# A change to a kernel

A Trainium2 kernel in raw Bass. Each change is traced through the code before it is run; then its result is given, and at the end why.

## The inputs

From the reference program:

~~~python
kernel_name = 'mk_gnn_preln_d4_gnn_r8_2ea745'
~~~

The reference program's inputs, by name, type and shape:

~~~text
x: float32 [12500, 64]
src: int32 [212500]
dst: int32 [212500]
edge_attr_64: float32 [212500, 64]
edge_attr_8: float32 [212500, 8]
edge_type_8: int32 [212500]
L0_gnn_W1: float32 [128, 128]
L0_gnn_b1: float32 [128]
L0_gnn_W2: float32 [128, 128]
L0_gnn_b2: float32 [128]
L0_gnn_W3: float32 [128, 64]
L0_gnn_b3: float32 [64]
L1_gnn_edge_matrix: float32 [8, 4096]
L1_gnn_w_ih: float32 [192, 64]
L1_gnn_w_hh: float32 [192, 64]
L1_gnn_b_ih: float32 [192]
L1_gnn_b_hh: float32 [192]
L2_gnn_pp_W1: float32 [64, 64]
L2_gnn_pp_b1: float32 [64]
L2_gnn_pp_W2: float32 [64, 64]
L2_gnn_pp_b2: float32 [64]
L2_gnn_pi_W1: float32 [128, 64]
L2_gnn_pi_b1: float32 [64]
L2_gnn_pi_W2: float32 [64, 64]
L2_gnn_pi_b2: float32 [64]
L2_gnn_pi_W3: float32 [64, 512]
L2_gnn_ii_W1: float32 [64, 64]
L2_gnn_ii_b1: float32 [64]
L2_gnn_ii_W2: float32 [64, 64]
L2_gnn_ii_b2: float32 [64]
L3_gnn_W1_l: float32 [64, 128]
L3_gnn_b1: float32 [128]
L3_gnn_W1_r: float32 [64, 128]
L3_gnn_W2_l: float32 [128, 64]
L3_gnn_b2: float32 [64]
L3_gnn_W2_r: float32 [128, 64]
~~~

## The kernel

This version passes the check below. Parts that the changes do not touch are left out, as marked.

~~~python
import concourse.bass as bass
from concourse import mybir
from contextlib import ExitStack
F32 = mybir.dt.float32
I32 = mybir.dt.int32
BF16 = mybir.dt.bfloat16
FP16 = mybir.dt.float16
ALU = mybir.AluOpType
ACT = mybir.ActivationFunctionType
AX = mybir.AxisListType
P128 = 128
D = 64
H = 128
NT = 8
NBAS = 8
CE = 512
TL = CE // P128
W = 64
RING = 8
# ... lines 20 to 22 left out
GB = GN // P128
PB = 16
SN = 256
SB = SN // P128
WAIT_TURNS = 5
WN = 4
# ... lines 29 to 34 left out
BS = BD // SUB
# ... lines 36 to 39 left out
EPS = 1e-5
CLIP = 40.0
def build_gnn(nc, t, out, n_nodes, chunks, np_nodes):
    NP, CH = np_nodes, chunks
    ITERS = CH // RING
# ... lines 45 to 62 left out
    with ctx:
# ... lines 64 to 71 left out
        tab_u = dram("tab_u", [NP, D])
        tab_v = dram("tab_v", [NP, D])
# ... lines 74 to 117 left out
        stat = sb("stat", [P128, 4, SB])
# ... lines 119 to 151 left out
        def by_block(tile_):
            return tile_.rearrange("p (k c) -> p k c", k=SB)
# ... lines 154 to 158 left out
        next_h = by_block(node_mem(896, SB * D))
        square = by_block(node_mem(1024, SB * D))
        rows_out = by_block(node_mem(1152, SB * H))
        sum2 = node_mem(12 * CE, SN)
        square2 = by_block(node_mem(12 * CE + SN, SB * D))
# ... lines 164 to 195 left out
        def carve(width):
            first = free_at[0]
# ... lines 198 to 250 left out
        def bank(n):
            return ps[:, n * 512:(n + 1) * 512]
# ... lines 253 to 276 left out
        gru_of = Flow("gru", staged=1, turned=2, lifted=2, formed=3, shaped=3, mixed=2, ordered=20, normed=1, settled=1,
# ... lines 278 to 281 left out
        act_turn = sem("act_turn")
# ... lines 283 to 313 left out
        decoding = sem("decoding")
# ... lines 315 to 361 left out
        def done(g, it, u, back=0):
            return g + it * RING + (u + 1 + RING - back)
        def done2(g, it, u, back=0):
            return g + it * RP + (u + 1 + RP - back)
        def done2_of(n, g, it, u, step, back=0):
            return g * n + it * (RP * n) + (u * n + step + 1 + RP * n - back)
        def done_of(n, g, it, u, step, back=0):
            return g * n + it * (RING * n) + (u * n + step + 1 + RING * n - back)
        PARTS = [(b, min(b + PB, NB)) for b in range(0, NB, PB)]
# ... lines 371 to 380 left out
        def flow_value(flow, name, turn0, g, n=0):
            return (turn0 + g) * flow.adds[name] + (n + 1)
        def wait_flow(eng, flow, name, turn0, g, n=0):
            eng.wait_ge(flow.sems[name], flow_value(flow, name, turn0, g, n))
        def wait_free(eng, flow, turn0, g):
            eng.wait_ge(flow.sems["stored"], (turn0 + g) * flow.adds["stored"] + 16)
        def wait_flow_end(eng, turn, flow, P):
            eng.wait_ge(flow.sems["stored"], P * (SG * flow.adds["stored"]) + 16)
# ... lines 389 to 502 left out
        def _(sp):
# ... lines 504 to 511 left out
            for flow, dst, src in FIRST_STORED:
                sp.dma_start(dst, src).then_inc(flow.sems["stored"], 16)
# ... lines 514 to 523 left out
            def windows(e, rows, table, width, extra, used):
                wait_stores(sp, AFTER[e])
                with sp.Fori(0, P) as p:
# ... lines 527 to 529 left out
                    with sp.Fori(0, ITERS) as it:
                        base = bases_of(mybir.EngineType.SP, it * RING)
                        for u in range(RING):
# ... lines 533 to 537 left out
                            sp.dma_start(mov[rows, u % SL, :].bitcast(I32),
                                         t["dst_row"][:, bass.ds((it * RING + u) * CE, CE)].to_broadcast([D, CE])) \
                              .then_inc(win_loaded[u], 16)
                            sp.dma_start(win[rows, u % SL, 0:width], table[bass.ds(base[u], W), :]) \
# ... lines 542 to 551 left out
            windows(0, slice(D, P128), tab_g, H, [(mov[0:D], t["ea64_T"])], used0)
# ... lines 553 to 560 left out
            for j in range(NG):
                for k in range(GB):
                    rows = slice((j * GB + k) * (P128 * NT), (j * GB + k + 1) * (P128 * NT))
                    sp.wait_ge(msg_settled, j * GB + k + 1)
                    sp.dma_start(tab_msg[rows, :].rearrange("(p t) c -> p (t c)", t=NT), outs[:, k, :]) \
                      .then_inc(stored[k], 16)
            def store_rows(flow, g, turn0, tables, tile_):
                sp.wait_ge(flow.sems["settled"], flow_value(flow, "settled", turn0, g) + (flow is gru_of))
                sp.sem_inc(sp_turn, 1)
                for n, table in enumerate(tables):
                    sp.dma_start(table[bass.ds(g * SN, SN), :].rearrange("(k p) c -> p k c", p=P128),
                                 tile_(g)[:, :, n * D:(n + 1) * D]).then_inc(flow.sems["stored"], 16)
# ... lines 573 to 579 left out
            behind = WAIT_TURNS + 1
            with sp.Fori(0, P) as p:
                turn0 = sp.snap(p * SG)
                groups0 = sp.snap(p * (ITERS - 1))
# ... lines 584 to 588 left out
                def take_starts(g):
                    sp.wait_ge(slots_taken, groups0 + g + 1)
                    sp.sem_inc(sp_turn, 1)
                    sp.dma_start(st_i[:, 0:WN], start_tab[bass.ds(g * GW, GW), :]).then_inc(starts_in, 16)
                    sp.dma_start(st_i[:, WN:WN + 1], start_tab[bass.ds(g * GW + 1, GW), 0:1],
# ... lines 594 to 596 left out
                def load_slots(g, part):
                    firsts = nc.values_load_multi_w_load_instructions(
                        e0_list[:, part * FR:(part + 1) * FR], engines=[mybir.EngineType.SP], min_val=0, max_val=CH * CE,
                        skip_runtime_bounds_check_because="the list holds counts of edges")[1]
                    if part == GW // FR - 1:
                        list_starts(g + 1)
                    for n in range(FR):
                        k = part * FR + n
                        sp.dma_start(wsrc[k:k + 1, :], src_lin[0:1, bass.ds(firsts[n], P128)]).then_inc(slots_in, 16)
                def store_piece(it, m):
                    sp.wait_ge(moved_out, pieces0 + (it - 2) * (GW // 2) + (8 * m + 8 + 2))
                    sp.sem_inc(sp_turn, 1)
                    for part, cols in zip(adj, (slice(0, BC), slice(BC, NBS))):
                        sp.dma_start(part[bass.ds((it - 2) * (SN // SUB) + m, 1)].rearrange("a p b d -> p (a b) d"),
                                     staging[m % 2][:, cols, :]).then_inc(adj_out[m % 2], 16)
                def turn(it, load=True, pieces=True, first_piece=True, uv=True):
                    if load:
                        take_starts(it)
                    for part in range(GW // FR):
                        if load:
# ... lines 617 to 624 stand in the diff
                turn(0, pieces=False, first_piece=False, uv=False)
                turn(1, pieces=False, uv=False)
                with sp.Fori(2, behind) as it:
                    turn(it, uv=False)
                with sp.Fori(behind, ITERS - 1) as it:
                    turn(it)
                turn(ITERS - 1, load=False, first_piece=False)
                for n in range(ITERS - behind, SG):
                    store_rows(gru_of, n, turn0, [tab_u, tab_v], lambda g: rows_out)
# ... lines 634 to 636 left out
            wait_flow_end(sp, sp_turn, gru_of, P)
            with sp.Fori(0, P) as p:
# ... lines 639 to 642 left out
                def load_turn(it, with_nodes):
                    base = bases_of(mybir.EngineType.SP, it * RING)
                    for u in range(RP):
# ... lines 646 to 649 left out
                        for s in range(2):
                            n = it * RING + (u * 2 + s)
                            rows = slice(s * D, (s + 1) * D)
                            sp.dma_start(mov[rows, u, :].bitcast(I32),
                                         t["dst_row"][:, bass.ds(n * CE, CE)].to_broadcast([D, CE])) \
                              .then_inc(pair_loaded[u], 16)
                            sp.dma_start(win[rows, u, rows], tab_v[bass.ds(base[u * 2 + s], W), :]) \
# ... lines 657 to 659 left out
                        if with_nodes and u == 1:
                            store_rows(sum_of, it - (WAIT_TURNS + 3), turn0, [tab_h], h_rows)
# ... lines 662 to 665 left out
                for n in range(ITERS - (WAIT_TURNS + 3), SG):
                    store_rows(sum_of, n, turn0, [tab_h], h_rows)
            wait_flow_end(sp, sp_turn, sum_of, P)
            def load_a(s_, j, c):
                sp.wait_ge(a_used, a_number(s_, j, c) + 1)
                if not isinstance(j, int):
                    sp.sem_inc(sp_turn, 1)
                rows = slice(j * BS, (j + 1) * BS) if isinstance(j, int) else bass.ds(j * BS, BS)
                n = c // (LOADS_A // 2)
                sp.dma_start(a_buf(c), adj[n][rows, :, CUTS[c] - n * BC:CUTS[c + 1] - n * BC, :].rearrange("s p b d -> p s b d")) \
# ... lines 676 to 693 left out
        def _(pool):
# ... lines 695 to 736 left out
            with pool.Fori(0, P) as p:
                g = pool.snap(p * CH)
                first = pool.snap(p * ITERS)
                def load_piece(it):
                    pool.dma_start(piece, t["ea8_T"][:, bass.ds(it * PW, PW)]).then_inc(piece_in, 16)
                def split_piece(it):
                    pool.wait_ge(piece_in, (first + it) * 16 + 16)
                    pool.sem_inc(pool_turn, 1)
                    nc.gpsimd.tensor_copy(piece_parts[0], piece).then_inc(piece_order, 1)
                    pool.wait_ge(piece_order, (first + it) * 4 + 1)
                    nc.gpsimd.tensor_tensor(piece, piece, piece_parts[0], ALU.subtract).then_inc(piece_order, 1)
                    pool.wait_ge(piece_order, (first + it) * 4 + 2)
                    pool.sem_inc(pool_turn, 1)
                    nc.gpsimd.tensor_copy(piece_parts[1], piece).then_inc(piece_order, 1)
                    pool.wait_ge(piece_order, (first + it) * 4 + 3)
                    nc.gpsimd.tensor_tensor(piece_parts[2], piece, piece_parts[1], ALU.subtract).then_inc(piece_order, 1)
                    pool.wait_ge(piece_order, (first + it) * 4 + 4)
# ... lines 754 to 767 left out
                with pool.Fori(0, ITERS) as it:
# ... lines 769 to 774 left out
                    pool.wait_ge(parts_out, (first + it) * 48 + 48)
# ... lines 776 to 806 left out
            wait_flow_end(pool, pool_turn, gru_of, P)
# ... lines 808 to 813 left out
            def gather_rest(s_, table):
                with pool.Fori(0, P) as p:
                    first = pool.snap(p * CH)
                    with pool.Fori(0, RC) as c:
                        pool.wait_ge(rest_listed[s_], (first + c) * 2 + 1)
# ... lines 819 to 827 left out
            with pool.Fori(0, JB) as j:
                load_own(j)
                wait_flow(pool, conv_of, "settled", 0, of_group(j, 1))
# ... lines 831 to 834 left out
        def _(dve):
            for s_, n in ((idx_ready, RING), (selT_built, RING), (sel_built, RING),
                          (agg_added, RING), (hid1_ready, RING), (clipped2, RING),
                          (hid2_ready, RING), (z_done, NBAS * RP), (slots_taken, 1), (sum_order, 5), (gru_of.sems["settled"], 1), (rest_added[0], 1), (rest_added[1], 1)):
# ... lines 839 to 867 left out
            nc.vector.tensor_reduce(out=flag[:, TMP], in_=excess, axis=AX.X, op=ALU.max).then_inc(flagged, 1)
# ... lines 869 to 920 left out
            def set_windows(e, p):
# ... lines 922 to 932 left out
                if e == 2:
                    for s in range(2):
                        rows = slice(s * D, (s + 1) * D)
# ... lines 936 to 952 left out
            def edge_phase(e, make, pieces=None, side=None):
# ... lines 954 to 956 left out
                else:
                    dve.wait_ge(acc_cleared, P * ((e - 1) * SG))
                    dve.sem_inc(dve_turn, 1)
                    wait_flow_end(dve, dve_turn, gru_of, P)
# ... lines 961 to 1106 left out
            def norm_pair(i):
                blocks_i = slice(i * 2 * GB, (i + 1) * 2 * GB)
                rows, to = x[:, blocks_i, :], h[:, blocks_i, :]
                squares = ring_mem[:, 0:2 * GB * D].rearrange("p (k c) -> p k c", k=2 * GB)
                across = [P128, 2 * GB, D]
                total, var, root, step_ = (mean[:, n_ * 2 * GB:(n_ + 1) * 2 * GB] for n_ in range(4))
                order(nc.vector.tensor_reduce(out=total, in_=rows, axis=AX.X, op=ALU.add))
                order(nc.vector.scalar_tensor_tensor(out=to, in0=total.unsqueeze(2).to_broadcast(across),
                                                     scalar=-1.0 / D, in1=rows, op0=ALU.mult, op1=ALU.add))
                order(nc.vector.tensor_tensor(squares, to, to, ALU.mult))
                order(nc.vector.tensor_reduce(out=var, in_=squares, axis=AX.X, op=ALU.add))
                order(nc.vector.tensor_scalar(var, var, 1.0 / D, EPS, ALU.mult, ALU.add))
                order(nc.vector.tensor_scalar(root.bitcast(I32), var.bitcast(I32), 1, None, ALU.logical_shift_right))
                order(nc.vector.tensor_scalar(root.bitcast(I32), root.bitcast(I32), -1.0, float(0x5F3759DF),
                                              ALU.mult, ALU.add))
                for _ in range(3):
                    order(nc.vector.tensor_tensor(step_, var, root, ALU.mult))
                    order(nc.vector.scalar_tensor_tensor(out=step_, in0=step_, scalar=-0.5, in1=root,
                                                         op0=ALU.mult, op1=ALU.mult))
                    order(nc.vector.scalar_tensor_tensor(out=root, in0=step_, scalar=1.5, in1=root,
                                                         op0=ALU.add, op1=ALU.mult))
                nc.vector.scalar_tensor_tensor(out=to, in0=to, scalar=0.0, in1=root.unsqueeze(2).to_broadcast(across),
# ... lines 1129 to 1146 left out
            order(nc.vector.scalar_tensor_tensor(out=step_down, in0=dst_line[:, 1:EW + 1], scalar=0.0, in1=step_down,
                                                 op0=ALU.is_ge, op1=ALU.mult))
            order(nc.vector.tensor_reduce(out=flag[:, UNSORTED], in_=step_down, axis=AX.X, op=ALU.max))
            dve.wait_ge(counts_formed, 2)
            nc.vector.tensor_copy(starts_i, bank(1)[0:NB, 0:P128]).then_inc(laid_out, 1)
            def clear_sums(e, turn0, g):
                cols = acc[0:D, bass.ds(g * SN, SN)]
# ... lines 1154 to 1188 stand in the diff
                v = by_block(bank(1))
                def candidate(g):
                    wait_flow(dve, f, "shaped", t0_, g)
                    clear_sums(1, t0_, g)
                    nc.vector.tensor_tensor(cand, gates[:, :, 0:D], v[:, :, 3 * D:4 * D], ALU.mult) \
                        .then_inc(f.sems["mixed"], 1)
                    wait_flow(dve, f, "mixed", t0_, g)
# ... lines 1196 to 1218 stand in the diff
                def result(g):
                    wait_flow(dve, f, "formed", t0_, g)
                    clear_sums(2, t0_, g)
                    rows = x[:, bass.ds(g * SB, SB), :]
                    nc.vector.scalar_tensor_tensor(out=rows, in0=by_block(bank(7)[:, SN:SN + SB * D]),
                                                   scalar=flag[:, LAST], in1=rows, op0=ALU.mult, op1=ALU.add) \
# ... lines 1225 to 1266 stand in the diff
                    else:
                        dve.wait_ge(hot_built, hots0 + (it - 1) * GW)
                    nc.vector.tensor_copy(codes, bank(1)[:, 0:2 * GW]).then_inc(codes_here, 1)
                def build(u):
                    def hots(it):
                        if u == 0:
                            dve.wait_ge(codes_here, groups0 + it - 1)
# ... lines 1274 to 1283 stand in the diff
                order(nc.vector.tensor_copy(xp_part(q, 0), rows))
                order(nc.vector.tensor_tensor(rows, rows, xp_part(q, 0), ALU.subtract))
                order(nc.vector.tensor_copy(xp_part(q, 1), rows))
                nc.vector.tensor_tensor(xp_part(q, 2), rows, xp_part(q, 1), ALU.subtract).then_inc(split, 1)
            def rest_of_sums(s_, RC):
                order(nc.vector.memset(flag[:, AT], 0.0))
                with dve.Fori(0, P) as p:
                    set_windows(3 + s_, p)
                    first = dve.snap(p * CH)
                    with dve.Fori(0, RC) as c:
                        base = bases_of(mybir.EngineType.DVE, c, 1)
                        dve.wait_ge(rest_added[s_], first + c + 1)
                        nc.vector.tensor_scalar(idx[:, 0, :], src_i[:, bass.ds(c * TL, TL)], 0.0, None, ALU.add) \
                            .then_inc(rest_listed[s_], 1)
                        nc.vector.tensor_tensor(sel_r, rel[:, bass.ds(c * TL, TL)].unsqueeze(2).to_broadcast([P128, TL, W]),
                                                iota_w[:, :].unsqueeze(1).to_broadcast([P128, TL, W]), ALU.is_equal) \
                            .then_inc(rest_listed[s_], 1)
                        dve.wait_ge(rest_summed[s_], first + c + 1)
# ... lines 1302 to 1304 left out
            def sum_block(s_, j, even):
                n0 = 5 * JB * s_
                def after(n):
                    dve.wait_ge(sum_order, 5 * j + (n0 + 5 + n))
# ... lines 1309 to 1311 left out
                after(1)
                nc.vector.tensor_tensor(sum_b, sum_b, bank(6 + even)[0:D, :], ALU.add).then_inc(sum_order, 1)
                after(2)
                nc.vector.tensor_tensor(sum_b, sum_b, bank(4 + even)[0:D, :], ALU.add).then_inc(sum_order, 1)
                after(3)
# ... lines 1317 to 1319 left out
                after(4)
                nc.vector.tensor_scalar(cols, cols, flag[0:D, KEEP], None, ALU.mult).then_inc(sum_order, 1)
            def hidden(j, half_):
                f, g = conv_of, of_group(j, half_)
                left = by_block(bank(1)[:, 0:SB * H])
# ... lines 1325 to 1330 left out
            def rows_q(j, half_):
                f, g = conv_of, of_group(j, half_)
                q = by_block(bank(3)[:, 0:SB * H])
                wait_flow(dve, f, "formed", 0, g, 1)
                wait_free(dve, f, 0, g)
                nc.vector.tensor_copy(rows_o, q[:, :, 0:D]).then_inc(f.sems["ordered"], 1)
                rows = x[:, bass.ds(g * SB, SB), :]
                nc.vector.tensor_tensor(rows, rows, q[:, :, D:2 * D], ALU.add)
# ... lines 1339 to 1345 left out
                nc.vector.tensor_tensor(q_three[:, :, 2 * D:3 * D], left_q, q_three[:, :, D:2 * D], ALU.subtract) \
                    .then_inc(f.sems["settled"], 1)
            def result(j, half_):
# ... lines 1349 to 1356 left out
                ins.then_inc(f.sems["settled"], 1)
            edge_phase(1, plain(1, row_i), gru_pieces, adjacency)
            order(nc.vector.tensor_tensor(flag[:, SPILLS], flag[:, UNSORTED], flag[:, IS_BAD], ALU.max))
            nc.vector.scalar_tensor_tensor(out=flag[0:GW, SPILLS], in0=most, scalar=float(P128), in1=flag[0:GW, SPILLS],
# ... lines 1361 to 1391 left out
        def _(act):
# ... lines 1393 to 1397 left out
            for name, first, last in ((x_ahead, 0, ahead), (x_loaded, ahead, NB))[:1 + (ahead < NB)]:
                act.dma_start(x[:, first:last, :],
                              t["x"][first * P128:last * P128, :].rearrange("(b p) c -> p b c", p=P128)).then_inc(name, 16)
            act.preload_act_table_set("sqrt_and_others")
            def square(q):
                part = slice(*PARTS[q])
                act.wait_ge(first_centred, q + 1)
                nc.scalar.activation(squares_nb[:, part], h[:, part], ACT.Square).then_inc(first_squared, 1)
            def root(q):
                part = slice(*PARTS[q])
# ... lines 1408 to 1410 left out
            def lift_first(j):
# ... lines 1412 to 1414 left out
                nc.scalar.activation(hT[0:D, j % 2, :], bank(j % 2)[0:D, :], ACT.Copy).then_inc(first_lifted, 1)
            def copy_rows(j):
# ... lines 1417 to 1419 left out
                nc.scalar.activation(outs[:, j % GB, :], bank(2 + j % GB), ACT.Copy).then_inc(act_copied, 1)
            act.wait_ge(consts, N_CONSTS)
            for q in range(min(2, len(PARTS))):
                square(q)
            root(0)
            act.wait_ge(bias_rt, 48)
            for j in range(NG):
                q, n = j // GB, j % GB
                lift_first(j)
                if n == 0 and q + 2 < len(PARTS):
                    square(q + 2)
                if n == 1 and q + 1 < len(PARTS):
                    root(q + 1)
# ... lines 1433 to 1438 left out
            with act.Fori(0, P) as p:
# ... lines 1440 to 1456 left out
                def move(it, u, _):
                    act.wait_ge(hid_summed, done(g, it, u))
                    act.wait_ge(agg_done, done(g, it, u, 2))
                    nc.scalar.activation(moved[:, u % 2, :], bank(4 + u % 2)[:, 0:W], ACT.Copy).then_inc(hid_moved, 1)
                chunk_loop(act, [(6, move), (2, soften_size), (4, soften(clipped2, softened2, soft2))])
            def lift_rows(j):
                act.wait_ge(rows_turned, j + 1)
                nc.scalar.activation(hT[0:D, j % 2, :], bank(2 + j % 2)[0:D, :], ACT.Copy).then_inc(rows_lifted, 1)
            lift_rows(0)
            lift_rows(1)
            for j in range(NG):
                for k in range(GB):
                    act.wait_ge(msg_formed, j * GB + k + 1)
                    act.wait_ge(stored[k], j * 16 + stores_by("T1", k))
                    nc.scalar.activation(outs[:, k, :], bank(4 + k), ACT.Copy).then_inc(msg_settled, 1)
                if j + 2 < NG:
                    lift_rows(j + 2)
            for q in range(SRC_ROUNDS):
                act.wait_ge(src_turned, q + 1)
                cols = min(512, EW - q * 512)
                nc.scalar.activation(src_t[:, q * 512:q * 512 + cols], bank((2, 3, 0)[q % 3])[:, 0:cols], ACT.Copy) \
# ... lines 1478 to 1481 left out
            def take_sums(flow, ga, turn0, g, rows, to, with_h):
                chunks = g * RING + WAIT_TURNS * RING if not isinstance(g, int) or (g + WAIT_TURNS) * RING < CH else CH
                act.wait_ge(agg_added, ga + (chunks + RING))
                act.sem_inc(act_turn, 1)
                if with_h:
                    nc.scalar.activation(own_h, h[:, bass.ds(g * SB, SB), :], ACT.Copy)
                nc.scalar.activation(to[0:rows, :], acc[0:rows, bass.ds(g * SN, SN)], ACT.Copy) \
                    .then_inc(flow.sems["staged"], 1)
            def taken(flow, name, turn0, g):
                wait_flow(act, flow, name, turn0, g)
                act.sem_inc(act_turn, 1)
            def gru_chain(ga, turn0, g, move):
                f = gru_of
                move(0)
                take_sums(f, ga, turn0, g, D, own_sum, True)
                wait_flow(act, f, "turned", turn0, g)
                nc.scalar.activation(hT[0:D, 0, 0:SN], bank(0)[0:D, 0:SN], ACT.Copy).then_inc(f.sems["lifted"], 1)
# ... lines 1499 to 1516 stand in the diff
                turn0 = act.snap(p * SG)
                hots0 = act.snap(p * (WG * GW))
                stores0 = act.snap(p * (WG * 64))
                def move_windows(it):
                    def move(u):
                        for n in range(SW // 2):
                            i = u * (SW // 2) + n
                            m, at_ = i // 8, i % 8
                            act.wait_ge(hot_used, hots0 + (it - 2) * GW + (2 * i + 2 + HOTS))
                            act.sem_inc(act_turn, 1)
                            if at_ == 0:
                                act.wait_ge(adj_out[m % 2], stores0 + (it - 2) * 64 + (m // 2 * 32 + 16))
                                act.sem_inc(act_turn, 1)
                            pair_ = ps[:, (4 + i % 2 * 2) * 512:(6 + i % 2 * 2) * 512].rearrange("p (w c) -> p w c", w=2)
                            nc.scalar.activation(
                                staging[m % 2][:, :, at_ * 2 * WN:(at_ + 1) * 2 * WN].rearrange("p b (w d) -> p w b d", w=2),
                                pair_[:, :, 0:CW].rearrange("p w (b d) -> p w b d", d=WN), ACT.Copy).then_inc(moved_out, 1)
                    return move
                with act.Fori(2, WAIT_TURNS + 1) as it:
                    move = move_windows(it)
                    for u in range(RING):
                        move(u)
# ... lines 1539 to 1542 left out
            wait_adj(act, act_turn, P)
            act.preload_act_table_set("exp_and_others")
            with act.Fori(0, P) as p:
                g = act.snap(p * PAIRS)
                ga = act.snap((P * 2 + p) * CH)
                def move_inter(it, u, _):
                    act.wait_ge(inter_done, done2(g, it, u))
                    act.wait_ge(z_done, done2_of(NBAS, g, it, u, NBAS - 1, 2 * NBAS))
                    for s in range(2):
                        for h_ in range(2):
                            ins = nc.scalar.activation(inter[h_ * D:(h_ + 1) * D, u % 2, s, :],
                                                       bank(u % 2)[s * D:(s + 1) * D, :], ACT.Copy)
# ... lines 1555 to 1559 left out
                def move_tan(it, u, _):
                    act.wait_ge(tan_turned, done2(g, it, u))
                    act.wait_ge(agg_done, done(ga, it, 2 * u + 1, 4))
                    nc.scalar.activation(tan[:, u % 2], bank(5).rearrange("p (k c) -> p k c", k=TL), ACT.Copy) \
# ... lines 1564 to 1568 left out
            wait_flow_end(act, act_turn, sum_of, P)
            f = conv_of
            with act.Fori(0, SG2) as g:
                wait_flow(act, f, "turned", 0, g)
                nc.scalar.activation(hT[0:D, 0, 0:SN], bank(0)[0:D, 0:SN], ACT.Copy).then_inc(f.sems["lifted"], 1)
                wait_flow(act, f, "formed", 0, g)
                nc.scalar.activation(self_part, by_block(bank(1)[:, SB * H:2 * SB * H]), ACT.Copy) \
# ... lines 1576 to 1579 left out
                nc.scalar.activation(tT[:, 0, 0:SN], bank(2)[:, 0:SN], ACT.Copy).then_inc(f.sems["lifted"], 1)
                taken(conv_of, "settled", 0, g)
# ... lines 1582 to 1584 left out
            with act.Fori(0, SG2) as g:
                taken(out_of, "settled", 0, g)
# ... lines 1587 to 1589 left out
        def _(pe):
# ... lines 1591 to 1634 left out
            for flow, _, _ in FIRST_STORED:
                pe.wait_ge(flow.sems["stored"], 16)
# ... lines 1637 to 1734 left out
            def gru_pieces(turn0, groups0):
                f = gru_of
                def turn_own(g):
                    wait_flow(pe, f, "staged", turn0, g)
                    pe.sem_inc(pe_turn, 1)
                    pe.wait_ge(f.sems["settled"], (turn0 + g) + 1)
# ... lines 1741 to 1744 left out
                def gru(g):
                    wait_flow(pe, f, "lifted", turn0, g)
                    pe.wait_ge(codes_here, groups0 + (g + WAIT_TURNS) if not isinstance(g, int) or g + WAIT_TURNS < ITERS - 1
                               else groups0 + (ITERS - 1))
# ... lines 1749 to 1753 left out
                    last.then_inc(f.sems["formed"], 1)
                def turn_next(g):
                    wait_flow(pe, f, "normed", turn0, g)
                    pe.sem_inc(pe_turn, 1)
                    for k in range(SB):
                        last = nc.tensor.transpose(bank(0)[0:D, k * P128:(k + 1) * P128], next_h[:, k, :], ident[:, :])
                    last.then_inc(f.sems["turned"], 1)
                def pp1(g):
                    wait_flow(pe, f, "lifted", turn0, g, 1)
                    mm(bank(0)[0:D, SN:2 * SN], w_pp1[:, :], hT[0:D + 1, 1, 0:SN], start=True, stop=True) \
                        .then_inc(f.sems["formed"], 1)
                def rows_uv(g):
                    wait_flow(pe, f, "shaped", turn0, g, 2)
                    for k in range(SB):
# ... lines 1768 to 1774 stand in the diff
                pairs0 = pe.snap(p * (WG * GW // 2))
                def turn_codes(it):
                    pe.wait_ge(codes_laid, groups0 + it)
                    pe.sem_inc(pe_turn, 1)
                    for n, of in enumerate((lo_f, code_f)):
                        last = nc.tensor.transpose(bank(1)[:, n * GW:(n + 1) * GW], of, ident[0:GW, 0:GW])
                    last.then_inc(codes_turned, 1)
                def form(u):
                    def windows(it):
                        for w in range(u * SW, (u + 1) * SW):
                            pe.wait_ge(hot_built, hots0 + (it - 2) * GW + (w + 1))
                            if w % 2 == 0:
                                pe.wait_ge(moved_out, pairs0 + (it - 2) * (GW // 2) + (w // 2 + 1))
                            mm(bank(4 + w % 4)[:, 0:CW], hot_lo[w % HOTS], hot_hi[w % HOTS], start=True, stop=True) \
                                .then_inc(hot_used, 1)
# ... lines 1790 to 1796 stand in the diff
                ga = pe.snap((P * 2 + p) * CH)
                turn0 = pe.snap(p * SG)
                here = gathered_here(2, p)
                def inter_stage(it, u, _):
                    pe.wait_ge(selT_built, gs + it * RP + (u + 1 + RING))
                    pe.wait_ge(inter_moved, done2(g, it, u, 2))
# ... lines 1803 to 1839 left out
                def result2(g):
# ... lines 1841 to 1844 left out
                    last.then_inc(sum_of.sems["formed"], 1)
# ... lines 1846 to 1851 left out
            def turn_own(j, half_):
# ... lines 1853 to 1858 left out
            def conv1(j, half_):
# ... lines 1860 to 1868 left out
                last.then_inc(f.sems["formed"], 1)
# ... lines 1870 to 1876 left out
            def conv2(j, half_):
# ... lines 1878 to 1883 left out
                last.then_inc(f.sems["formed"], 1)
# ... lines 1885 to 1892 left out
            def sum_rest(s_, RC):
                with pe.Fori(0, P) as p:
                    first = pe.snap(p * CH)
                    with pe.Fori(0, RC) as c:
                        pe.wait_ge(rest_in[s_], (first + c) * (16 * TL) + 16 * TL)
                        pe.wait_ge(rest_listed[s_], (first + c) * 2 + 2)
# ... lines 1899 to 1942 left out
def lay_out(i, RNG=RING):
# ... lines 1944 to 1960 left out
    first = np.concatenate([a["dst"][::CE], np.zeros(chunks - len(a["dst"][::CE]), a["dst"].dtype)])
# ... lines 1962 to 1994 left out
~~~

## The check

Each version is built for the chip and then run in the instruction-level simulator with its race detector on. The run must end, and the outputs must be finite and agree with the reference within bounds. A version can fail by a data race, a semaphore race, a deadlock, NaN or inf, wrong values, a read of memory that it has not written, or a refusal by the build. The simulator fills memory that was never written with NaN and refuses most reads of bytes that still belong to an earlier tile.

## Change 1, to the kernel above

~~~diff
--- before.py
+++ after.py
@@ -617,8 +617,8 @@
                             load_slots(it, part)
                         if pieces and part in (0, 2, 4):
                             store_piece(it, part // 2 + 1)
-                        if uv and part == 5:
-                            store_rows(gru_of, it - behind, turn0, [tab_u, tab_v], lambda g: rows_out)
+                    if uv:
+                        store_rows(gru_of, it - behind, turn0, [tab_u, tab_v], lambda g: rows_out)
                     if first_piece:
                         store_piece(it + 1, 0)
                 list_starts(0)
@@ -1154,35 +1154,46 @@
                 nc.vector.tensor_scalar(cols, cols, flag[0:D, KEEP], None, ALU.mult).then_inc(acc_cleared, 1)
             def turn_base(e, p):
                 return dve.snap(p * SG)
-            def norm_group(flow, turn0, g, first, to, squares):
+            running = []
+            def advance():
+                if running and next(running[0], "over") == "over":
+                    running.pop()
+            def finish_running():
+                while running:
+                    advance()
+            def begin(chain):
+                finish_running()
+                running.append(chain)
+                advance()
+            def norm_group(flow, turn0, g, first, to, squares, done_as):
                 ordered = flow.sems["ordered"]
                 n = [first]
                 def after(ins):
                     ins.then_inc(ordered, 1)
+                    yield
                     dve.wait_ge(ordered, flow_value(flow, "ordered", turn0, g, n[0]))
                     n[0] += 1
                 rows = x[:, bass.ds(g * SB, SB), :]
                 small = [P128, SB, D]
                 dve.sem_inc(dve_turn, 1)
-                after(nc.vector.tensor_reduce(out=stat[:, 0, :], in_=rows, axis=AX.X, op=ALU.add))
-                after(nc.vector.scalar_tensor_tensor(out=to, in0=stat[:, 0, :].unsqueeze(2).to_broadcast(small),
-                                                     scalar=-1.0 / D, in1=rows, op0=ALU.mult, op1=ALU.add))
-                after(nc.vector.tensor_tensor(squares, to, to, ALU.mult))
-                after(nc.vector.tensor_reduce(out=stat[:, 1, :], in_=squares, axis=AX.X, op=ALU.add))
-                after(nc.vector.tensor_scalar(stat[:, 1, :], stat[:, 1, :], 1.0 / D, EPS, ALU.mult, ALU.add))
+                yield from after(nc.vector.tensor_reduce(out=stat[:, 0, :], in_=rows, axis=AX.X, op=ALU.add))
+                yield from after(nc.vector.scalar_tensor_tensor(out=to, in0=stat[:, 0, :].unsqueeze(2).to_broadcast(small),
+                                                                scalar=-1.0 / D, in1=rows, op0=ALU.mult, op1=ALU.add))
+                yield from after(nc.vector.tensor_tensor(squares, to, to, ALU.mult))
+                yield from after(nc.vector.tensor_reduce(out=stat[:, 1, :], in_=squares, axis=AX.X, op=ALU.add))
+                yield from after(nc.vector.tensor_scalar(stat[:, 1, :], stat[:, 1, :], 1.0 / D, EPS, ALU.mult, ALU.add))
                 var, root, step_ = (stat[:, n_, :] for n_ in (1, 2, 3))
-                after(nc.vector.tensor_scalar(root.bitcast(I32), var.bitcast(I32), 1, None, ALU.logical_shift_right))
-                after(nc.vector.tensor_scalar(root.bitcast(I32), root.bitcast(I32), -1.0, float(0x5F3759DF),
-                                              ALU.mult, ALU.add))
+                yield from after(nc.vector.tensor_scalar(root.bitcast(I32), var.bitcast(I32), 1, None, ALU.logical_shift_right))
+                yield from after(nc.vector.tensor_scalar(root.bitcast(I32), root.bitcast(I32), -1.0, float(0x5F3759DF),
+                                                         ALU.mult, ALU.add))
                 for _ in range(3):
-                    after(nc.vector.tensor_tensor(step_, var, root, ALU.mult))
-                    after(nc.vector.scalar_tensor_tensor(out=step_, in0=step_, scalar=-0.5, in1=root,
-                                                         op0=ALU.mult, op1=ALU.mult))
-                    after(nc.vector.scalar_tensor_tensor(out=root, in0=step_, scalar=1.5, in1=root,
-                                                         op0=ALU.add, op1=ALU.mult))
-                return nc.vector.scalar_tensor_tensor(out=to, in0=to, scalar=0.0,
-                                                      in1=root.unsqueeze(2).to_broadcast(small),
-                                                      op0=ALU.max, op1=ALU.mult)
+                    yield from after(nc.vector.tensor_tensor(step_, var, root, ALU.mult))
+                    yield from after(nc.vector.scalar_tensor_tensor(out=step_, in0=step_, scalar=-0.5, in1=root,
+                                                                    op0=ALU.mult, op1=ALU.mult))
+                    yield from after(nc.vector.scalar_tensor_tensor(out=root, in0=step_, scalar=1.5, in1=root,
+                                                                    op0=ALU.add, op1=ALU.mult))
+                nc.vector.scalar_tensor_tensor(out=to, in0=to, scalar=0.0, in1=root.unsqueeze(2).to_broadcast(small),
+                                               op0=ALU.max, op1=ALU.mult).then_inc(flow.sems[done_as], 1)
             def gru_pieces(p):
                 t0_ = turn_base(1, p)
                 f = gru_of
@@ -1196,23 +1207,25 @@
                     nc.vector.tensor_tensor(cand, cand, v[:, :, 2 * D:3 * D], ALU.add).then_inc(f.sems["mixed"], 1)
                 def update(g):
                     wait_flow(dve, f, "shaped", t0_, g, 1)
+                    begin(updating(g))
+                def updating(g):
                     nc.vector.tensor_tensor(delta, h[:, bass.ds(g * SB, SB), :], cand, ALU.subtract) \
                         .then_inc(f.sems["ordered"], 1)
+                    yield
                     wait_flow(dve, f, "ordered", t0_, g, 0)
                     nc.vector.tensor_tensor(delta, delta, gates[:, :, D:2 * D], ALU.mult).then_inc(f.sems["ordered"], 1)
+                    yield
                     wait_flow(dve, f, "ordered", t0_, g, 1)
                     nc.vector.tensor_tensor(delta, delta, cand, ALU.add).then_inc(f.sems["ordered"], 1)
+                    yield
                     wait_flow(dve, f, "ordered", t0_, g, 2)
                     rows = x[:, bass.ds(g * SB, SB), :]
                     nc.vector.scalar_tensor_tensor(out=rows, in0=delta, scalar=flag[:, LAST], in1=rows,
                                                    op0=ALU.mult, op1=ALU.add).then_inc(f.sems["ordered"], 1)
+                    yield
                     wait_flow(dve, f, "ordered", t0_, g, 3)
-                    norm_group(f, t0_, g, 4, next_h, square).then_inc(f.sems["normed"], 1)
-                def rows_uv(g):
-                    wait_flow(dve, f, "formed", t0_, g, 2)
-                    wait_free(dve, f, t0_, g)
-                    nc.vector.tensor_copy(rows_out, by_block(bank(0)[:, 0:SB * H])).then_inc(f.sems["settled"], 1)
-                return [(2, candidate), (3, update), (7, rows_uv)]
+                    yield from norm_group(f, t0_, g, 4, next_h, square, "normed")
+                return [(3, candidate), (4, update), (RING, lambda g: finish_running())]
             def sum_pieces(p):
                 t0_ = turn_base(2, p)
                 f = sum_of
@@ -1225,42 +1238,48 @@
                         .then_inc(f.sems["ordered"], 1)
                     wait_flow(dve, f, "ordered", t0_, g, 0)
                 def norm3(g):
-                    norm_group(f, t0_, g, 1, h[:, bass.ds(g * SB, SB), :], square2).then_inc(f.sems["settled"], 1)
+                    begin(norm_group(f, t0_, g, 1, h[:, bass.ds(g * SB, SB), :], square2, "settled"))
+                    finish_running()
                 return [(2, result), (3, norm3)]
             def adjacency(p):
                 groups0 = dve.snap(p * (ITERS - 1))
                 hots0 = dve.snap(p * (WG * GW))
                 def decode(it):
-                    def after(n):
-                        dve.wait_ge(decoding, (groups0 + it) * 6 + (n - 5))
                     dve.wait_ge(slots_in, (groups0 + it) * (16 * GW))
                     dve.sem_inc(dve_turn, 1)
                     dve.wait_ge(starts_in, (groups0 + it) * 32)
                     dve.sem_inc(dve_turn, 1)
+                    begin(decoding_of(it))
+                def decoding_of(it):
+                    def after(n):
+                        yield
+                        dve.wait_ge(decoding, (groups0 + it) * 6 + (n - 5))
                     nc.vector.tensor_copy(at_f.bitcast(I32), wsrc)
                     nc.vector.tensor_copy(st_f, st_i).then_inc(slots_taken, 1)
+                    yield
                     dve.wait_ge(slots_taken, (groups0 + it) + 1)
                     nc.vector.tensor_scalar(lo_f.bitcast(I32), at_f.bitcast(I32), P128 - 1, None, ALU.bitwise_and)
                     nc.vector.tensor_scalar(code_f.bitcast(I32), at_f.bitcast(I32), 7, 2, ALU.logical_shift_right,
                                             ALU.logical_shift_left).then_inc(decoding, 1)
-                    after(0)
+                    yield from after(0)
                     nc.vector.tensor_copy(lo_f, lo_f.bitcast(I32))
                     nc.vector.tensor_copy(code_f, code_f.bitcast(I32))
                     nc.vector.tensor_scalar(ends, st_f[:, 1:WN + 1], st_f[:, 0:1], None, ALU.subtract).then_inc(decoding, 1)
-                    after(1)
+                    yield from after(1)
                     nc.vector.tensor_scalar(at_f, slot_f, ends[:, 0:1], None, ALU.is_ge)
                     nc.vector.tensor_tensor(most, most, ends[:, WN - 1:WN], ALU.max)
                     nc.vector.tensor_scalar(none_f, slot_f, ends[:, WN - 1:WN], 1000.0, ALU.is_ge, ALU.mult) \
                         .then_inc(decoding, 1)
                     for n in range(1, WN - 1):
-                        after(n + 1)
+                        yield from after(n + 1)
                         nc.vector.scalar_tensor_tensor(out=at_f, in0=slot_f, scalar=ends[:, n:n + 1], in1=at_f,
                                                        op0=ALU.is_ge, op1=ALU.add).then_inc(decoding, 1)
-                    after(WN)
+                    yield from after(WN)
                     nc.vector.tensor_tensor(at_f, at_f, none_f, ALU.add).then_inc(decoding, 1)
-                    after(WN + 1)
+                    yield from after(WN + 1)
                     nc.vector.tensor_tensor(code_f, code_f, at_f, ALU.add).then_inc(codes_laid, 1)
                 def take_codes(it):
+                    finish_running()
                     dve.wait_ge(codes_turned, groups0 + it)
                     if isinstance(it, int):
                         dve.wait_ge(hot_used, hots0 + HOTS)
@@ -1274,10 +1293,12 @@
                         for w in range(u * SW, (u + 1) * SW):
                             dve.wait_ge(hot_used, hots0 + (it - 2) * GW + (w + 1))
                             nc.vector.tensor_scalar(hot_lo[w % HOTS], iota_h[:, 0:P128], codes[:, w:w + 1], None, ALU.is_equal)
+                            advance()
                             nc.vector.tensor_scalar(hot_hi[w % HOTS], iota_h[:, 0:CW], codes[:, GW + w:GW + w + 1], None, ALU.is_equal) \
                                 .then_inc(hot_built, 1)
+                            advance()
                     return hots
-                return [(1, 4, False, decode), (1, RING, False, take_codes), *((2, u, True, build(u)) for u in range(RING))]
+                return [(1, 3, False, decode), (1, RING, False, take_codes), *((2, u, True, build(u)) for u in range(RING))]
             def split_h(q):
                 b0, b1 = q * XB, min((q + 1) * XB, NBS)
                 rows = h[:, b0:b1, :]
@@ -1499,18 +1520,22 @@
                 move(1)
                 wait_flow(act, f, "formed", turn0, g)
                 nc.scalar.activation(gates, by_block(bank(1))[:, :, 0:2 * D], ACT.Sigmoid).then_inc(f.sems["shaped"], 1)
+                move(2)
                 wait_flow(act, f, "mixed", turn0, g, 1)
                 nc.scalar.activation(cand, cand, ACT.Tanh).then_inc(f.sems["shaped"], 1)
-                move(2)
                 move(3)
                 move(4)
+                move(5)
                 wait_flow(act, f, "turned", turn0, g, 1)
                 nc.scalar.activation(hT[0:D, 1, 0:SN], bank(0)[0:D, 0:SN], ACT.Copy).then_inc(f.sems["lifted"], 1)
-                move(5)
+                move(6)
                 wait_flow(act, f, "formed", turn0, g, 1)
                 nc.scalar.activation(tT[0:D, 0, 0:SN], bank(0)[0:D, SN:2 * SN], ACT.Tanh).then_inc(f.sems["shaped"], 1)
-                move(6)
                 move(7)
+                wait_flow(act, f, "formed", turn0, g, 2)
+                wait_free(act, f, turn0, g)
+                act.sem_inc(act_turn, 1)
+                nc.scalar.activation(rows_out, by_block(bank(0)[:, 0:SB * H]), ACT.Copy).then_inc(f.sems["settled"], 1)
             wait_stores(act, None)
             with act.Fori(0, P) as p:
                 ga = sums_whole(1, p)
@@ -1768,7 +1793,7 @@
                         last = mm(bank(0)[:, k * H:(k + 1) * H], tT[0:D + 1, 0, k * P128:(k + 1) * P128],
                                   w_uv[:, :], start=True, stop=True)
                     last.then_inc(f.sems["formed"], 1)
-                return [(1, turn_own), (2, gru), (5, turn_next), (6, pp1), (7, rows_uv)]
+                return [(1, turn_own), (2, gru), (6, turn_next), (7, pp1), (RING, rows_uv)]
             with pe.Fori(0, P) as p:
                 groups0 = pe.snap(p * (ITERS - 1))
                 hots0 = pe.snap(p * (WG * GW))
@@ -1790,7 +1815,7 @@
                     return windows
                 chunk_loop(pe, [(3, sum_stage(1, p, D, lambda u: gat(1, u), gathered_here(1, p), (2, 3)))],
                            nodes=(WAIT_TURNS + 1, gru_pieces(pe.snap(p * SG), groups0)),
-                           side=[(1, 6, False, turn_codes), *((2, u, True, form(u)) for u in range(RING))])
+                           side=[(1, 5, False, turn_codes), *((2, u, True, form(u)) for u in range(RING))])
             with pe.Fori(0, P) as p:
                 g = pe.snap(p * PAIRS)
                 gs = pe.snap(p * PAIRS + P * CH)
~~~

### Trace

1. Hunks in order.
- SP: `store_rows(gru_of, it - behind, ...)` moves from part 5 of the slot loads to after the part loop. It touches `settled`, `stored`, tab_u and tab_v.
- DVE: `running/advance/begin/finish_running` are new. `norm_group` becomes a generator over `stat`, `ordered` and the `done_as` semaphore.
- DVE gru pieces: candidate goes 2 to 3, update 3 to 4, `rows_uv` is removed, and a `(RING, finish_running)` piece is added. Touched: bank(1), cand, delta, x, next_h.
- `norm3`: begun, then finished at once.
- DVE adjacency: decode goes 4 to 3 and becomes a generator. `take_codes` finishes it. `hots` calls `advance()` twice per window.
- ACT: moves are shifted by one, and `rows_uv` arrives, reading bank(0), writing rows_out and incrementing `settled`.
- PE: turn_next 5 to 6, pp1 6 to 7, rows_uv 7 to RING, turn_codes 6 to 5.

2. Is the ACT copy legal and ordered? It reads PSUM bank(0), columns 0:256, and writes fp32 SBUF, and the Trainium skill's PSUM page lets ScalarE read PSUM. PE fills the bank in `rows_uv` and increments `formed`. ACT waits `flow_value(..., 2)` before the read. The next PE write there is `turn_own(g+1)`, which waits `settled >= turn0 + g + 2`. With DVE's start increment of 1, that value needs ACT's increment for g. The bank is ordered.

3. Can rows_out be overwritten under a store? ACT runs `wait_free`: stored >= (turn0+g)*32+16 with two stores of 16 each. At g=0 that is 16, from FIRST_STORED. At g=1 it is 48, both stores of turn 0. At g=5 it is 176. The next overwrite therefore follows both DMAs. Memory: next_h 896..1023, square 1024..1151, rows_out 1152..1407, no overlap among these.

4. `settled` now has increments from two engines, DVE's start value 1 and ACT's. Can they be mixed up? PE waits for 1 in turn_own(0), and ACT's first increment needs `formed` 2, which comes later than that PE wait. SP waits (turn0+g)+1+1 = 2 for g=0, which needs both. The two increments are ordered through staged, mixed and formed. No semaphore race shows.

5. Does the SP move stall a ring? In turn 6 (behind=6) SP stores pieces 1, 2 and 3, which need moves of the same trip, then waits `settled` for g=0, produced at the end of ACT's trip 6. Then store_piece(7, 0) waits on moves of trip 7. ACT needs adj_out for its pieces: m=3 in trip 6 needs the store of m=1, issued at part 0, before store_rows. Trip 7, m=0 needs the store of m=2 of trip 6, also earlier. take_starts(7) comes after, and decode(8) needs its slots. No cycle.

6. Norm chain count. `updating` yields 4 times and norm_group 7+9 = 16 times, so 20 yields and 21 operations. The Flow says ordered=20 and normed=1, and the waits are numbered 0..3 and 4..19. Each resume waits for the prior operation's own increment, so the RAW hazards stay closed despite the hot operations interleaved. `stat` is used by one chain only.

7. Steady pace. GW is left out; store_piece uses (8*m+8+2) against GW//2 with m up to 3, which fits GW=64, SW=8. One `build(u)` then gives 16 advances. With begin at position 4, even if update follows build(4), build(5) brings the chain to 17 operations and windows 48 and 49 finish it. PE turn_next is at 6, and form(5) is before it. Window 48's slot is free when HOTS >= 2. The steady trips do not visibly lock.

8. Bank 1: can turn_codes overwrite what candidate and the Sigmoid still read? At PE position 5, form(4) has already waited `hot_built` of position 4, which DVE issues after candidate(3), and candidate waited `shaped`. So the transposes come after those reads even if codes_laid is early. Closed for trips with hots.

9. Decode without helpers. The decode generator has 7 yields: slots_taken, after(0), after(1), after(2), after(3), after(4), after(5). The last operation increments `codes_laid`. In trips 2 and up, build(3) or build(4) supplies 16 advances. Trip 1 is different: decode starts at trip 1, so it runs with it=1. The builds start at trip 2, and their wait `(it - 2) * GW` has no meaning at it=1. Gru pieces start at turn 6, so no `begin(updating)` finishes the chain either. The question is who advances the decode in trip 1.

10. By the printed calls, only `take_codes`, at position RING, via `finish_running()`. So in trip 1, `codes_laid` is incremented after DVE has done all its chunk work for u=3..7. PE's turn_codes now sits at position 5 and waits `codes_laid >= groups0 + 1`. Before the change the whole decode stood at DVE position 4 and PE waited at 6. Now PE at 5 waits for DVE past 7.

11. Does DVE need PE during u=4..7? PE's sum stage has lag 3: at position 5 it has done at most chunk 2 of the trip, or chunk 1 if the side runs before the stage. Its sums alternate between banks (2, 3), so DVE must drain them soon and the drain lag cannot be long. If DVE adds chunk u-4 at u, then at u=7 it waits for chunk 3, which PE issues at position 6, behind turn_codes: a cycle. With lag 5 it needs chunk 2, which is there only if PE's stage precedes the side. Selection-slot reuse may also need a later agg_done. The DVE stage lags and loop order are in lines left out, so this remains open but tight.

12. Position RING for node pieces. DVE's side already used RING, but nodes used at most 7. Whether chunk_loop calls nodes at RING for PE is in left out lines. If it did not, PE rows_uv would never come and ACT would wait for `formed` 2 for ever, also a hang.

13. norm3 with `begin` then `finish_running` issues the same order as before. `take_codes` finishes decode before waiting `codes_turned`, so that pair does not wait on itself.

14. Weighing. The data paths, rows_out and bank 0 close by `wait_free`, `formed` 2 and `settled`. The weak place is trip 1: the decode chain starts at 3 with no `advance()` until RING, while PE blocks at 5 and DVE's own sums depend on PE. A hang there would be met first, on every schedule. The unseen lags leave a pass quite possible, but the forecast leans to deadlock.

Verdict before the run: it deadlocks (chance of passing: 44 in 100).

### Result

The version deadlocked.

~~~text
DeadlockException: Deadlock detected!
simulate(): machine quiescent with 5 timeline(s) still parked — deadlock:
  Core 0: PE waits for DVE, DVE waits for PE.
  The program has branches, so an instruction said to be still to come may never run.
  Core 0: PE is stuck at I-13822 (EventSemaphore, just before kernel.py:1805): codes_laid (Sem179) is 0 and must be >= 1. DVE I-5675 (TensorTensor, kernel.py:1280) would add 1, but comes 26 instructions after I-5624, where DVE is stuck; 2 more instructions would add to it.
  Core 0: DVE is stuck at I-5624 (EventSemaphore, just before kernel.py:985): agg_done (Sem236) is 434 and must be >= 435. PE I-13731 (Matmult, kernel.py:1673) adds 1 on each pass of its loop, and PE is stuck in that loop at I-13822; 47 more instructions would add to it.
  Core 0: PL is stuck at I-3513 (RegisterAlu, just before kernel.py:797): idx_ready (Sem231) is 23 and must be >= 24. DVE I-5429 (TensorScalarPtr, kernel.py:1009) adds 1 on each pass of its loop, and DVE is stuck in that loop at I-5624; 47 more instructions would add to it.
  Core 0: SP is stuck at I-1271 (EventSemaphore, just before kernel.py:610): moved_out (Sem184) is 2 and must be >= 10. ACT I-11281 (Activation, kernel.py:1556) would add 1, but comes 3 instructions after I-11276, where ACT is stuck; 63 more instructions would add to it.
  Core 0: ACT is stuck at I-11276 (EventSemaphore, just before kernel.py:1556): hot_used (Sem183) is 4 and must be >= 6. PE I-13900 (Matmult, kernel.py:1813) would add 1, but comes 32 instructions after I-13822, where PE is stuck; 127 more instructions would add to it.
~~~

## Trying a fix

Steps 9 to 11 found it: PE's `turn_codes` waits for `codes_laid` 1 in trip 1, while DVE waits for `agg_done` 435, 26 instructions before that increment. With no build helper there, `decode` has to finish its own chain before DVE's later chunk work.

~~~diff
--- before.py
+++ after.py
@@ -1251,4 +1251,6 @@
                     dve.sem_inc(dve_turn, 1)
                     begin(decoding_of(it))
+                    if isinstance(it, int):
+                        finish_running()
                 def decoding_of(it):
                     def after(n):
~~~

Trip 1 is likely the unrolled one, as the test in `take_codes` suggests, so its decode now ends at DVE position 3, before the stuck wait and two positions ahead of PE, as in the passing version. Later trips keep their interleaving, helped by `advance()`. Semaphore counts and memory stay unchanged. The remaining risk is a race on bank 1 or a later cycle around the pieces at RING, which the early deadlock hid; a pass is the likelier outcome. Chance of passing: 77 in 100.

The patched version passed the check.

The pass confirms that draining the decode at DVE position 3 in trip 1 frees the ring, and that trip 1 passes an integer there, which the forecast inferred from `take_codes`. The patch cures the fault; it gives up only the deferral in trips with an integer index. `update` has the same shape where no build runs, with `normed` awaited at PE's 6; it passed unpatched. The patched version was not run on a chip.

## Why change 1 failed

The rule, from the code and the message: a deferred increment must precede any wait of its own engine that needs work which another engine issues only after its wait for that increment. Before the change `decode` was issued whole at position 4, ahead of DVE's later waits, and PE waited at 6. A chip would hang as well: the Trainium skill's page on debugging hangs lists an unsatisfiable set of semaphore waits as a cause.

The trace in hindsight. The forecast of a deadlock was right, by the right cause. Steps 9 and 10 decided it. Step 11 supplied the return edge, DVE needing PE's sums, but only as a possibility, since the DVE stage lags are left out; the message settles it.

Step 7 assumed GW=64 and SW=8 and looked only at steady trips; it did not ask the same question of the turns without builds. Step 12's doubt, whether PE serves nodes at `RING`, rested on left-out lines; the patched version keeps that list and passes, so it is settled. Step 5 found no cycle at the moved SP store, and the pass bears that out.

To carry over. When an instruction chain is split so that another stage's body drives it, list the prologue and peeled trips in which that stage does not run, and check that the chain's own engine can reach the fallback drain without anything that another engine does only after its wait for the chain's last increment.
